# A change to a kernel

A Trainium2 kernel in raw Bass. Each change is traced through the code before it is run; then its result is given, and at the end why.

## The inputs

From the reference program:

~~~python
kernel_name = 'mk_flamingo_gated_d1_seqx_r4_30bc59'
~~~

The reference program's inputs, by name, type and shape:

~~~text
x: float32 [32, 112, 512]
ctx_2048: float32 [32, 375, 512]
mask_BxS2_bk0: bool [32, 375]
g_xattn: float32 [1]
g_ffn: float32 [1]
L0_ffn_Wg: float32 [512, 8]
L0_ffn_W: float32 [8, 512, 512]
L0_ffn_b: float32 [8, 512]
~~~

## The kernel

This version passes the check below. Parts that the changes do not touch are left out, as marked.

~~~python
from contextlib import ExitStack
import concourse.bass as bass
from concourse import mybir
F32 = mybir.dt.float32
F32R = mybir.dt.float32r
BF16 = mybir.dt.bfloat16
I32 = mybir.dt.int32
U32 = mybir.dt.uint32
U8 = mybir.dt.uint8
ALU = mybir.AluOpType
ACT = mybir.ActivationFunctionType
AX = mybir.AxisListType
P = 128
EPS = 1e-5
MASKED = -float(2**104)
TURN = 4
class Stage:
    def __init__(self, eng, name, shift):
        self.eng, self.reg = eng, eng.alloc_register(name)
        eng.reg_mov(self.reg, TURN + shift + 1)
    def number(self, j):
        return j.at + 1 if j.turn is None else self.eng.snap(self.reg)
    def begin(self, j):
        if j.turn is not None:
            self.eng.reg_add(self.reg, self.reg, 1)
class Count:
    def __init__(self, at, turn=None):
        self.at, self.turn = at, turn
    def plus(self, n):
        return Count(self.at + n, self.turn)
    def times(self, factor, more=0):
        if self.turn is None:
            return factor * self.at + more
        return self.turn * (factor * TURN) + (factor * self.at + more)
    def rounds(self, slots):
        if self.turn is None:
            return self.at // slots
        return self.turn * (TURN // slots) + self.at // slots
    def slot(self, slots):
        return self.at % slots
    def at_least(self, n):
        least = self.at if self.turn is None else TURN + self.at
        assert self.turn is None or least >= n
        return least >= n
    def within(self, n):
        return self.turn is not None or 0 <= self.at < n
def loop_end(last):
    return (last - 4) // TURN * TURN
def run(eng, first, last, body, loop_from=TURN):
    loop_to = loop_end(last)
    for n in range(first, loop_from):
        body(Count(n))
    with eng.Fori(loop_from // TURN, loop_to // TURN) as turn:
        for at in range(TURN):
            body(Count(at, turn))
    for n in range(loop_to, last):
        body(Count(n))
def build(nc, x, ctx, mask, g_attn, g_ffn, w_gate, w_exp, b_exp, out):
    B, S, D = x.shape
    M = ctx.shape[1]
    E = w_gate.shape[1]
    N = B * S
    KC = D // P
    MC = 3
    MP = M // MC
    ME = M + M % 2
    SCALE = 1.0 / float(D) ** 0.5
    REGION = 4096
    TILES = (N + E * (P - 1)) // P
    TAIL = loop_end(B + 2)
    SNAP = TAIL - 2
    EARLY = -(-(SNAP * S - E * (P - 1)) // P) // TURN * TURN
    NO_TOKEN = N
    LIST = E * REGION + P
    FILL = 64
# ... lines 76 to 78 left out
    mid = nc.dram_tensor("mid_rows", (N + 1, D), F32, kind="Internal").ap()
    mask_rows = nc.dram_tensor("mask_rows", (B, M), BF16, kind="Internal").ap()
    lst = nc.dram_tensor("token_list", (LIST, 4), F32, kind="Internal").ap()
    with ExitStack() as stack:
        def sb(name, shape, dt=F32):
            return stack.enter_context(nc.sbuf_tensor(name, shape, dt))
        def ps(name):
            return stack.enter_context(nc.psum_tensor(name, [P, 512], F32))
        def sem(name):
            return stack.enter_context(nc.semaphore(name))
# ... lines 89 to 91 left out
        before = sb("before", [P, P], BF16)
# ... lines 93 to 194 left out
        def weights_of(j):
            return prT_last if j.turn is None and j.at == B - 1 else prT
        def read_out_of(j):
            return read_last_ps if j.turn is None and j.at == B - 1 else read_ps
        y_ps = score_ps
        gate_ld, wg_ld, b_ld, mask_ld = sem("gate_ld"), sem("wg_ld"), sem("b_ld"), sem("mask_ld")
        w_ld = [sem(f"w_ld{i}") for i in range(2)]
        w_hi_ok, w_lo_ok = sem("w_hi_ok"), sem("w_lo_ok")
        x_ld = [sem(f"x_ld{i}") for i in range(4)]
        ctx_ld = [sem(f"ctx_ld{i}") for i in range(4)]
# ... lines 205 to 236 left out
        CONSTS = 16
        block = stack.enter_context(nc.Block())
        def make_map(eng, step, ok, late, part):
            tiles = TILES - EARLY if late else EARLY
            first = EARLY if late else 0
            if part == 1:
                step(eng.tensor_copy(til[:, :], til_i[:, :]))
                step(eng.tensor_tensor(jump[:, :], done[:, 1:E + 1], til[:, :], ALU.subtract))
                step(eng.tensor_tensor(left[:, :], til[:, :], done[:, 0:E], ALU.subtract))
            elif part == 2:
                step(eng.tensor_scalar(jump[:, :], jump[:, :], float(P), float(REGION), ALU.mult, ALU.add))
                step(eng.tensor_tensor(cum3[:, :, :], upto[:, :, :],
                                       left[:, :].rearrange("o (f e) -> o f e", f=1).to_broadcast([1, E, E]), ALU.mult))
                step(eng.tensor_reduce(cum[:, :], cum3[:, :, :], AX.X, ALU.add))
            elif part == 3:
                step(eng.tensor_tensor(past[:, 0:tiles, :], tile_no[:, 0:tiles, :],
                                       cum[:, :].rearrange("o (f e) -> o f e", f=1).to_broadcast([1, tiles, E]), ALU.is_ge))
                step(eng.tensor_reduce(t_exp[:, 0:tiles], past[:, 0:tiles, :], AX.X, ALU.add))
            elif part == 4:
                step(eng.tensor_tensor(past_jump[:, 0:tiles, :], past[:, 0:tiles, :],
                                       jump[:, :].rearrange("o (f e) -> o f e", f=1).to_broadcast([1, tiles, E]), ALU.mult))
                step(eng.tensor_reduce(t_jump[:, 0:tiles], past_jump[:, 0:tiles, :], AX.X, ALU.add))
            else:
                if late:
                    step(eng.tensor_scalar(first_row[:, :], done[:, 0:1], float(P), None, ALU.mult))
                    step(eng.tensor_scalar(t_jump[:, 0:tiles], t_jump[:, 0:tiles], first_row[:, :], None, ALU.add))
                step(eng.tensor_tensor(t_base[:, 0:tiles], tile_row[:, 0:tiles], t_jump[:, 0:tiles], ALU.add))
                eng.tensor_scalar(tile_base[:, first:first + tiles], t_base[:, 0:tiles], float(E * REGION), None,
                                  ALU.min).then_inc(ok, 1)
                eng.tensor_scalar(tile_expert[:, first:first + tiles], t_exp[:, 0:tiles], float(E - 1), None,
                                  ALU.min).then_inc(ok, 1)
                if not late:
                    step(eng.tensor_scalar(cum_cut[:, 1:E + 1], cum[:, :], float(EARLY), None, ALU.min))
                    eng.tensor_tensor(done[:, 0:E], cum_cut[:, 1:E + 1], cum_cut[:, 0:E], ALU.subtract).then_inc(ok, 1)
        @block.sync
        def _(sp):
            def load(j):
                sp.dma_start(x_sb[:, j.slot(4), :], x_rows[bass.ds(j.times(S), S), :]).then_inc(x_ld[j.slot(4)], 16)
                sp.dma_start(ctx_sb[0:MP, j.slot(4), :, :],
                             ctx[bass.ds(j.times(1), 1), :, :].rearrange("o (c p) d -> p (o c) d", c=MC)
                             ).then_inc(ctx_ld[j.slot(4)], 16)
            def load_mask(j):
                sp.dma_start(mask_row[:, j.slot(4), :], mask_rows[bass.ds(j.times(1), 1), :]
                             ).then_inc(mask_in[j.slot(4)], 16)
            def load_w(w):
                sp.dma_start(w_raw[:, w.slot(2), :], w_exp[bass.ds(w.times(P), P), :]).then_inc(w_ld[w.slot(2)], 16)
# ... lines 283 to 310 left out
            def batch(i):
                if i.plus(2).within(B):
                    sp.wait_ge(w_lo_ok, i.times(1, 1))
                    load_w(i.plus(2))
                sp.wait_ge(x2_ok, i.times(1, 1))
                sp.dma_start(mid[bass.ds(i.times(S), S), :], x2[:, :]).then_inc(mid_st[i.slot(2)], 16)
                if i.plus(4).within(B):
                    load(i.plus(4))
                    load_mask(i.plus(4))
            run(sp, 0, B - 2, batch)
            def load_list(t):
                base = sp.value_load(tile_base[0:1, bass.ds(t.times(1), 1)], min_val=0, max_val=LIST - P)
                if t.at_least(4):
                    sp.wait_ge(take_ok, t.times(1, -3))
                sp.dma_start(li[:, bass.ds(t.times(1), 1), :].rearrange("p o c -> p (o c)"), lst[bass.ds(base, P), :]
                             ).then_inc(list_ld[t.slot(4)], 16)
# ... lines 327 to 344 left out
        def _(pool):
# ... lines 346 to 360 left out
            def split(w):
                pool.tensor_tensor(w_lo[:, bass.ds(w.times(D), D)], w_raw[:, w.slot(2), :],
                                   w_hi[:, bass.ds(w.times(D), D)].bitcast(F32), ALU.subtract).then_inc(w_lo_ok, 1)
            def stats1(j):
                a = j.slot(2)
                if j.at_least(2):
                    pool.wait_ge(xn_ok, j.times(1, -1))
                pool.wait_ge(mv1_ok, j.times(1, 1))
                pool.tensor_tensor(ve1[:, a, 0:1], mv1[:, a, 1:2], eps[0:S, :], ALU.add).then_inc(ve1_ok, 1)
                pool.tensor_tensor(ve1[:, a, 1:2], mv1[:, a, 0:1], minus[0:S, :], ALU.mult).then_inc(ve1_ok, 1)
                pool.wait_ge(ve1_ok, j.times(2, 1))
                pool.tensor_tensor(ln1[:, a, 0:1], ve1[:, a, 0:1], half[0:S, :], ALU.pow).then_inc(rs1_ok, 1)
                pool.wait_ge(ve1_ok, j.times(2, 2))
                pool.wait_ge(rs1_ok, j.times(1, 1))
                pool.tensor_tensor(ln1[:, a, 1:2], ve1[:, a, 1:2], ln1[:, a, 0:1], ALU.mult).then_inc(nm1_ok, 1)
            def name(j):
                b = j.slot(4)
                if j.at_least(4):
                    pool.wait_ge(list_st[b], j.rounds(4) * 16)
                pool.tensor_copy(pay[:, b, 0:1], token_ids[0:S, bass.ds(j.times(1), 1)]).then_inc(id_ok, 1)
# ... lines 381 to 393 left out
            def file(j):
                now = filing.number(j)
                pool.wait_ge(pos_ok, now)
                pool.wait_ge(scale_ok, now)
                filing.begin(j)
                pool.indirect_dma_start(lst, bass.IndirectOffsetOnAxis(pos[:, j.slot(4):j.slot(4) + 1], 0),
                                        pay[:, j.slot(4), :], None).then_inc(list_st[j.slot(4)], 16)
# ... lines 401 to 420 left out
            def late_constants():
                pool.memset(b_pick[:, :, :], 0.0).then_inc(pick_ok, 1)
                for i in range(3):
                    pool.wait_ge(pick_ok, i + 1)
                    pool.affine_select(out=b_pick[:, :, :], in_=b_pick[:, :, :], compare_op=ALU.not_equal, fill=1.0,
                                       base=-E * i, pattern=[[-1, E], [0, P]], channel_multiplier=1).then_inc(pick_ok, 1)
                pool.memset(unused[:, :, :], 0.0).then_inc(fill_ok, 1)
                pool.wait_ge(fill_ok, 1)
                pool.memset(unused[:, :, 0:1], float(NO_TOKEN)).then_inc(fill_ok, 1)
            def batch(i):
# ... lines 431 to 437 left out
                if at in (B - 1, B + 1):
                    tile(Count(-2 if at == B - 1 else 1))
                if i.plus(-2).within(B):
                    if i.plus(-2).at == 0 and i.turn is None:
# ... lines 442 to 464 left out
            def scatter(t):
                b = t.slot(4)
                now = scattering.number(t)
                pool.wait_ge(put_ok, now)
                pool.wait_ge(y_ok, now)
                scattering.begin(t)
                pool.indirect_dma_start(out, bass.IndirectOffsetOnAxis(put[:, b:b + 1], 0), res[:, b, :], None,
                                        bounds_check=N - 1, oob_is_err=False).then_inc(out_st[b], 16)
            def tile(i):
                if i.plus(4).within(TILES):
                    gather(i.plus(4))
                if i.within(TILES):
                    scatter(i)
            def batch_and_tiles(i):
                batch(i)
                at = i.at if i.turn is None else 0
                if at == B - 2:
                    tile(Count(-4))
                    tile(Count(-3))
                if at == B:
                    tile(Count(-1))
                    tile(Count(0))
            run(pool, -3, B + 2, batch_and_tiles)
            pool.wait_ge(zero_st, 16)
            for s in range(2):
                pool.wait_ge(mid_st[s], 16 * (B // 2))
            run(pool, 2, TILES, tile)
        @block.scalar
        def _(act):
            act.wait_ge(gate_ld, 32)
            act.activation(gate_th[:, :], gate_in[:, :], ACT.Tanh).then_inc(th_ok, 1)
            def ctx_part(j, k):
                act.wait_ge(ctxT_mm, j.times(4, k + 1))
                if k == 0 and j.at_least(1):
                    act.wait_ge(score_mm, j.times(1))
                act.activation(ctxT_hi[:, k, 0:M], ctx_ps[k % 2][:, 0:M], ACT.Copy).then_inc(ctxT_hi_ok, 1)
            def tile(t):
                act.wait_ge(rnT_mm, t.times(1, 1))
                if t.at_least(2):
                    act.wait_ge(y_mm, t.times(1, -1))
                act.activation(rnT_hi[:, t.slot(2), :], row_ps[t.slot(2)][:, :], ACT.Copy).then_inc(rnT_hi_ok, 1)
            def weights(j):
                a = j.slot(2)
                act.wait_ge(nbias_ok, j.times(1, 1))
                if j.at_least(1):
                    act.wait_ge(prT_mm, j.times(1))
                if j.at_least(2):
                    act.wait_ge(rinv_ok, j.times(1, -1))
                act.activation(pr[:, :], score_ps[a][0:S, 0:M], ACT.Exp, bias=nbias[:, a:a + 1], scale=SCALE,
                               accum_out=psum_row[:, a:a + 1]).then_inc(pr_ok, 1)
            def turned_weights(j):
                act.wait_ge(prT_mm, j.times(1, 1))
                if j.at_least(1) and weights_of(j) is prT:
                    act.wait_ge(read_mm, j.times(1))
                act.activation(weights_of(j)[:, :, :].rearrange("p c s -> p (c s)"), prob_ps[0:MP, 0:MC * S], ACT.Copy
                               ).then_inc(prT_ok, 1)
            def turned_x(j):
                act.wait_ge(xnT_mm, j.times(1, 1))
                if j.at_least(1):
                    act.wait_ge(score_mm, j.times(1))
                act.activation(xnT_hi[:, :, :].rearrange("p k s -> p (k s)"), xT_ps[:, 0:KC * S],
                               ACT.Copy).then_inc(xnT_hi_ok, 1)
            def apply1(j):
                a = j.slot(2)
                act.wait_ge(nm1_ok, j.times(1, 1))
                if j.at_least(1):
                    act.wait_ge(xnT_mm, j.times(1))
                act.activation(xn[:, :], x_sb[:, j.slot(4), :], ACT.Identity, bias=ln1[:, a, 1:2],
                               scale=ln1[:, a, 0:1]).then_inc(xn_ok, 1)
            def batch(i):
                at = i.at if i.turn is None else 0
                ahead, soon, gated = i.plus(1), i.plus(2), i.plus(-1)
                if at in (B, B + 1):
                    tile(Count(0 if at == B else 2))
                if at == B - 2:
                    turned_weights(i)
                if soon.within(B):
                    apply1(soon)
                j = i.plus(-2)
                if j.within(B):
                    act.wait_ge(lsh_ok, j.times(1, 1))
                    act.activation(lexp[:, :], lsh[:, j.slot(2), :], ACT.Exp,
                                   accum_out=lsum[:, j.slot(2):j.slot(2) + 1]).then_inc(lsum_ok, 1)
                if i.within(B) and at < B - 2:
                    turned_weights(i)
                if soon.within(B):
                    ctx_part(soon, 0)
                    ctx_part(soon, 1)
                if at == B:
                    tile(Count(1))
                if at == B - 2:
                    weights(ahead)
                if gated.within(B):
                    act.wait_ge(xn2T_mm, gated.times(1, 1))
                    if gated.at_least(1):
                        act.wait_ge(lg_mm, gated.times(1))
                    act.activation(xn2T[:, :, :].rearrange("p k s -> p (k s)"), x2T_ps[:, 0:KC * S], ACT.Copy
                                   ).then_inc(xn2T_ok, 1)
                if soon.within(B):
                    if at != -2:
                        turned_x(soon)
                    ctx_part(soon, 2)
                if ahead.within(B):
                    act.wait_ge(w_ld[ahead.slot(2)], ahead.rounds(2) * 16 + 16)
                if soon.within(B):
                    ctx_part(soon, 3)
                    if at == -2:
                        turned_x(soon)
                if ahead.within(B):
                    if at == B - 2:
                        turned_weights(ahead)
                    act.activation(w_hi[:, bass.ds(ahead.times(D), D)], w_raw[:, ahead.slot(2), :], ACT.Copy
                                   ).then_inc(w_hi_ok, 1)
                    if at != B - 2:
                        weights(ahead)
            run(act, -2, B + 2, batch)
            run(act, 3, TILES, tile)
        @block.vector
        def _(dve):
            dve.wait_ge(mask_ld, 16)
            dve.tensor_scalar(mask_add[:, :], mask_u8[:, :], -1.0, -MASKED, ALU.add, ALU.mult).then_inc(mask_ok, 1)
            dve.tensor_reduce(any_valid[:, :], mask_u8[:, :], AX.X, ALU.max).then_inc(mask_ok, 1)
            aggregating1 = Stage(dve, "aggregating1", 3)
            aggregating2 = Stage(dve, "aggregating2", -1)
            def stats1(j):
                a = j.slot(2)
                dve.wait_ge(x_ld[j.slot(4)], j.rounds(4) * 16 + 16)
                dve.bn_stats(st1[:, a, :], x_sb[:, j.slot(4), :]).then_inc(st1_ok, 1)
            def aggregate1(j):
                a = j.slot(2)
                now = aggregating1.number(j)
                if j.at_least(2):
                    dve.wait_ge(nm1_ok, j.times(1, -1))
                dve.wait_ge(st1_ok, now)
                aggregating1.begin(j)
                dve.bn_aggr(mv1[:, a, :], st1[:, a, :]).then_inc(mv1_ok, 1)
            def which_valid():
                dve.wait_ge(mask_ok, 2)
                dve.wait_ge(const, 7)
                dve.tensor_scalar(any_diag[:, :], ident[0:B, 0:B], any_valid[:, :], None, ALU.mult).then_inc(any_ok, 1)
                dve.wait_ge(valid_mm, 1)
                dve.wait_ge(th_ok, 1)
                dve.tensor_scalar(gv[:, :], valid_ps, gate_th[:, 0:1], None, ALU.mult).then_inc(gv_ok, 1)
            def split_biases():
                dve.wait_ge(b_ld, 16)
                dve.tensor_copy(b_part[0][:, :], b_raw).then_inc(b_ok, 1)
                dve.wait_ge(b_ok, 1)
                dve.tensor_tensor(b_rest[0], b_raw, b_part[0][:, :], ALU.subtract).then_inc(b_ok, 1)
                dve.wait_ge(b_ok, 2)
                dve.tensor_copy(b_part[1][:, :], b_rest[0]).then_inc(b_ok, 1)
                dve.wait_ge(b_ok, 3)
                dve.tensor_tensor(b_rest[1], b_rest[0], b_part[1][:, :], ALU.subtract).then_inc(b_ok, 1)
                dve.wait_ge(b_ok, 4)
                dve.tensor_copy(b_part[2][:, :], b_rest[1]).then_inc(b_ok, 1)
                dve.wait_ge(gv_ok, 1)
                dve.wait_ge(const, 11)
                dve.wait_ge(acc_ok, 1)
            def residual(j):
                a = j.slot(2)
                if j.at_least(1):
                    before = j.plus(-1)
                    dve.wait_ge(mid_st[before.slot(2)], before.rounds(2) * 16 + 16)
                dve.wait_ge(rscale_ok, j.times(1, 1))
                dve.wait_ge(read_mm, j.times(1, 1))
                dve.scalar_tensor_tensor(x2[:, :], read_out_of(j)[0:S, :], rscale[:, a:a + 1], x_sb[:, j.slot(4), :],
                                         ALU.mult, ALU.add).then_inc(x2_ok, 1)
            def stats2(j):
                dve.wait_ge(x2_ok, j.times(1, 1))
                dve.bn_stats(st2[:, j.slot(2), :], x2[:, :]).then_inc(st2_ok, 1)
            def aggregate2(j):
                now = aggregating2.number(j)
                if j.at_least(2):
                    dve.wait_ge(rs2_ok, j.times(1, -1))
                dve.wait_ge(st2_ok, now)
                aggregating2.begin(j)
                dve.bn_aggr(mv2[:, j.slot(2), :], st2[:, j.slot(2), :]).then_inc(mv2_ok, 1)
            def choose(j, part):
                a = j.slot(2)
                if part == 0:
                    dve.wait_ge(lg_mm, j.times(1, 1))
                    dve.tensor_reduce(lmax[:, :], lg_ps, AX.X, ALU.max).then_inc(lmax_ok, 1)
                elif part == 1:
                    dve.wait_ge(lmax_ok, j.times(1, 1))
                    if j.at_least(2):
                        dve.wait_ge(lsum_ok, j.times(1, -1))
                    dve.tensor_scalar(lsh[:, a, :], lg_ps, lmax[:, :], None, ALU.subtract).then_inc(lsh_ok, 1)
                elif part == 2:
                    dve.wait_ge(lsh_ok, j.times(1, 1))
                    dve.scalar_tensor_tensor(key[:, :], lsh[:, a, :], 0.0, rev[0:S, :], ALU.is_ge, ALU.mult
                                             ).then_inc(key_ok, 1)
                elif part == 3:
                    dve.wait_ge(key_ok, j.times(1, 1))
                    dve.tensor_reduce(kmax[:, :], key[:, :], AX.X, ALU.max).then_inc(kmax_ok, 1)
                else:
                    dve.wait_ge(kmax_ok, j.times(1, 1))
                    dve.tensor_scalar(hot[:, a, :], key[:, :], kmax[:, :], None, ALU.is_equal).then_inc(hot_ok, 1)
            def place(j):
                a, b = j.slot(2), j.slot(4)
                dve.wait_ge(rank_mm, j.times(1, 1))
                dve.tensor_tensor(posm[:, :], rank_ps, hot[:, a, :], ALU.mult).then_inc(posm_ok, 1)
                dve.tensor_tensor(acc[0:S, :], acc[0:S, :], hot[:, a, :], ALU.add).then_inc(acc_ok, 1)
                dve.wait_ge(lsum_ok, j.times(1, 1))
                dve.reciprocal(linv[:, :], lsum[:, a:a + 1]).then_inc(linv_ok, 1)
                dve.wait_ge(posm_ok, j.times(1, 1))
                dve.tensor_reduce(pos_f[:, :], posm[:, :], AX.X, ALU.add).then_inc(posf_ok, 1)
                dve.wait_ge(id_ok, j.times(1, 1))
                dve.wait_ge(linv_ok, j.times(1, 1))
                dve.tensor_scalar(pay[:, b, 1:2], linv[:, :], gate_th[0:S, 1:2], None, ALU.mult
                                  ).then_inc(scale_ok, 1)
                dve.wait_ge(posf_ok, j.times(1, 1))
                dve.tensor_copy(pos[:, b:b + 1], pos_f[:, :]).then_inc(pos_ok, 1)
            def take_rows(t):
                dve.wait_ge(list_ld[t.slot(4)], t.rounds(4) * 16 + 16)
                if t.at_least(4):
                    dve.wait_ge(row_ld[t.slot(4)], t.rounds(4) * 16)
                dve.tensor_copy(take[:, t.slot(4):t.slot(4) + 1],
                                li[:, bass.ds(t.times(1), 1), 0:1].rearrange("p o c -> p (o c)")).then_inc(take_ok, 1)
            def tile(i):
                t = i.plus(4)
                if t.within(TILES):
                    take_rows(t)
                t = i.plus(1)
                if t.within(TILES):
                    dve.wait_ge(rnT_mm, t.times(1, 1))
                    if t.at_least(2):
                        dve.wait_ge(y_mm, t.times(1, -1))
                    dve.wait_ge(rnT_hi_ok, t.times(1, 1))
                    dve.tensor_tensor(rnT_lo[:, t.slot(2), :], row_ps[t.slot(2)][:, :],
                                      rnT_hi[:, t.slot(2), :].bitcast(F32), ALU.subtract).then_inc(rnT_ok, 1)
                t = i.plus(2)
                if t.within(TILES):
                    dve.wait_ge(row_ld[t.slot(4)], t.rounds(4) * 16 + 16)
                    if t.at_least(2):
                        dve.wait_ge(rnT_mm, t.times(1, -1))
                    dve.tensor_scalar(rn[:, t.slot(2), :], rows[:, t.slot(4), :],
                                      li[:, bass.ds(t.times(1), 1), 3:4].rearrange("p o c -> p (o c)"),
                                      li[:, bass.ds(t.times(1), 1), 2:3].rearrange("p o c -> p (o c)"),
                                      ALU.subtract, ALU.mult).then_inc(rn_ok, 1)
                t = i
                if t.within(TILES):
                    b = t.slot(4)
                    if t.at_least(4):
                        dve.wait_ge(out_st[b], t.rounds(4) * 16)
                    dve.tensor_copy(put[:, b:b + 1], li[:, bass.ds(t.times(1), 1), 0:1].rearrange("p o c -> p (o c)")
                                    ).then_inc(put_ok, 1)
                    dve.wait_ge(y_mm, t.times(1, 1))
                    dve.scalar_tensor_tensor(res[:, b, :], y_ps[t.slot(2)][:, :],
                                             li[:, bass.ds(t.times(1), 1), 1:2].rearrange("p o c -> p (o c)"),
                                             rows[:, b, :], ALU.mult, ALU.add).then_inc(y_ok, 1)
            early_steps, late_steps = [0], [0]
            def early_step(ins):
                early_steps[0] += 1
                ins.then_inc(early_map_step, 1)
                dve.wait_ge(early_map_step, early_steps[0])
            def late_step(ins):
                late_steps[0] += 1
                ins.then_inc(late_map_step, 1)
                dve.wait_ge(late_map_step, late_steps[0])
            def read_counts(late):
                dve.wait_ge(count_mm, late + 1)
                dve.wait_ge(prT_ok, B if late else TAIL + 1)
                dve.tensor_scalar(cnt_i[:, :], count_ps, float(P - 1) if late else 0.0, None, ALU.add
                                  ).then_inc(count_ok, 1)
                dve.wait_ge(count_ok, 2 * late + 1)
                dve.tensor_scalar(til_i[:, :], cnt_i[:, :], 7, None, ALU.arith_shift_right).then_inc(count_ok, 1)
            def batch_and_tiles(i):
                at = i.at if i.turn is None else 0
                batch(i)
                if at == TAIL:
                    dve.wait_ge(count_ok, 2)
                    make_map(dve, early_step, early_map_ok, 0, 1)
                if at == TAIL + 1:
                    for part in range(2, 6):
                        make_map(dve, early_step, early_map_ok, 0, part)
                if at == B - 2:
                    tile(Count(-4))
                if at == B:
                    tile(Count(0))
            def apply2(j):
                dve.wait_ge(rs2_ok, j.times(1, 1))
                if j.at_least(1):
                    dve.wait_ge(xn2T_mm, j.times(1))
                dve.tensor_scalar(xn2[:, :], x2[:, :], mv2[:, j.slot(2), 0:1], pay[:, j.slot(4), 2:3],
                                  ALU.subtract, ALU.mult).then_inc(xn2_ok, 1)
            def low_part(j, k):
                dve.wait_ge(ctxT_hi_ok, j.times(4, k + 1))
                dve.tensor_tensor(ctxT_lo[:, k, 0:M], ctx_ps[k % 2][:, 0:M], ctxT_hi[:, k, 0:M].bitcast(F32), ALU.subtract
                                  ).then_inc(ctxT_ok, 1)
            def greatest(j):
                a = j.slot(2)
                dve.wait_ge(score_mm, j.times(1, 1))
                dve.tensor_reduce(nmax[:, a:a + 1], score_ps[a][0:S, 0:M], AX.X, ALU.max, negate=True
                                  ).then_inc(max_ok, 1)
            def exp_bias(j):
                a = j.slot(2)
                dve.wait_ge(max_ok, j.times(1, 1))
                if j.at_least(2):
                    dve.wait_ge(pr_ok, j.times(1, -1))
                dve.tensor_scalar(nbias[:, a:a + 1], nmax[:, a:a + 1], SCALE, None, ALU.mult).then_inc(nbias_ok, 1)
            def batch(i):
                at = i.at if i.turn is None else 0
                read, gated, soon, later = i.plus(-1), i.plus(-2), i.plus(2), i.plus(3)
                a = i.slot(2)
                if read.within(B):
                    residual(read)
                if at == B:
                    dve.wait_ge(w_lo_ok, B)
                    tile(Count(-1))
                if gated.within(B):
                    choose(gated, 0)
                if read.within(B):
                    stats2(read)
                if gated.within(B):
                    choose(gated, 1)
                if i.within(B):
                    dve.wait_ge(pr_ok, i.times(1, 1))
                    dve.reciprocal(rinv[:, a:a + 1], psum_row[:, a:a + 1]).then_inc(rinv_ok, 1)
                if read.within(B):
                    aggregate2(read)
                if gated.within(B):
                    choose(gated, 2)
                if i.within(B):
                    dve.wait_ge(rinv_ok, i.times(1, 1))
                    dve.tensor_tensor(rscale[:, a:a + 1], rinv[:, a:a + 1], gv[0:S, bass.ds(i.times(1), 1)], ALU.mult
                                      ).then_inc(rscale_ok, 1)
                if gated.within(B):
                    choose(gated, 3)
                    choose(gated, 4)
                if at == B - 1:
                    tile(Count(-3))
                    dve.wait_ge(w_lo_ok, B - 1)
                    tile(Count(-2))
                if at == TAIL:
                    read_counts(0)
                if i.plus(1).within(B) and at != -1:
                    greatest(i.plus(1))
                if read.within(B):
                    apply2(read)
                if i.plus(1).within(B) and at != -1:
                    exp_bias(i.plus(1))
                if soon.within(B):
                    low_part(soon, 0)
                    low_part(soon, 1)
                if at == B + 1:
                    tile(Count(1))
                if gated.within(B):
                    place(gated)
                if soon.within(B) and at != -2:
                    turned_x(soon)
                if soon.within(B):
                    low_part(soon, 2)
                if later.within(B) and at != -1:
                    stats1(later)
                if soon.within(B):
                    low_part(soon, 3)
                if at == -1:
                    greatest(Count(0))
                    stats1(later)
                    exp_bias(Count(0))
                if soon.within(B) and at == -2:
                    turned_x(soon)
                if later.within(B):
                    aggregate1(later)
                if at == -3:
                    which_valid()
                if at == -1:
                    split_biases()
            def turned_x(j):
                dve.wait_ge(xnT_hi_ok, j.times(1, 1))
                dve.tensor_tensor(xnT_lo[:, :, :].rearrange("p k s -> p (k s)"), xT_ps[:, 0:KC * S],
                                  xnT_hi[:, :, :].rearrange("p k s -> p (k s)").bitcast(F32), ALU.subtract
                                  ).then_inc(xnT_ok, 1)
            run(dve, -3, B + 2, batch_and_tiles)
            for n in range(2, 2 * TURN):
                tile(Count(n))
                if n == 2:
                    read_counts(1)
                    dve.wait_ge(count_ok, 4)
                    dve.wait_ge(early_map_ok, 3)
                if n < 7:
                    make_map(dve, late_step, late_map_ok, 1, n - 1)
            run(dve, 2 * TURN, TILES, tile, loop_from=2 * TURN)
        @block.tensor
        def _(pe):
            def ctx_turn(j, k, gated=None):
                if k == 0:
                    pe.wait_ge(ctx_ld[j.slot(4)], j.rounds(4) * 16 + 16)
                if k >= 2 or j.at_least(1):
                    pe.wait_ge(ctxT_ok, j.times(4, k - 1))
                for c in range(MC):
                    last = pe.transpose(ctx_ps[k % 2][:, c * MP:(c + 1) * MP],
                                        ctx_sb[0:MP, j.slot(4), c, k * P:(k + 1) * P], ident[0:MP, 0:MP])
                    if c == MC - 1:
                        last.then_inc(ctxT_mm, 1)
                    if gated is not None:
                        gate(gated, c)
            def x_turn(j):
                pe.wait_ge(xn_ok, j.times(1, 1))
                for k in range(KC):
                    last = pe.transpose(xT_ps[:, k * S:(k + 1) * S], xn[:, k * P:(k + 1) * P],
                                        ident[0:S, 0:S])
                last.then_inc(xnT_mm, 1)
            def x2_turn(j):
                pe.wait_ge(xn2_ok, j.times(1, 1))
                for k in range(KC):
                    last = pe.transpose(x2T_ps[:, k * S:(k + 1) * S], xn2[:, k * P:(k + 1) * P],
                                        ident[0:S, 0:S])
                last.then_inc(xn2T_mm, 1)
            def gate(j, k):
                if k == 0:
                    pe.wait_ge(xn2T_ok, j.times(1, 1))
                    if j.at_least(1):
                        pe.wait_ge(posm_ok, j.times(1))
                last = pe.matmul(lg_ps, xn2T[:, k, :], wg_sb[:, k, :], start=(k == 0), stop=(k == KC - 1))
                if k == KC - 1:
                    last.then_inc(lg_mm, 1)
            def scores(j):
                a = j.slot(2)
                pe.wait_ge(xnT_ok, j.times(1, 1))
                pe.wait_ge(ctxT_ok, j.times(4, 4))
                for k in range(KC):
                    pe.matmul(score_ps[a][0:S, 0:ME], xnT_hi[:, k, :], ctxT_hi[:, k, :], start=(k == 0), stop=False)
                    pe.matmul(score_ps[a][0:S, 0:ME], xnT_lo[:, k, :], ctxT_hi[:, k, :], start=False, stop=False)
                    pe.matmul(score_ps[a][0:S, 0:ME], xnT_hi[:, k, :], ctxT_lo[:, k, :], start=False, stop=False)
                pe.wait_ge(mask_in[j.slot(4)], j.rounds(4) * 16 + 16)
                pe.matmul(score_ps[a][0:S, 0:M], ones_bf[0:1, 0:S], mask_row[0:1, j.slot(4), :],
                          start=False, stop=True).then_inc(score_mm, 1)
            def turn_weights(j):
                pe.wait_ge(pr_ok, j.times(1, 1))
                for c in range(MC):
                    last = pe.transpose(prob_ps[0:MP, c * S:(c + 1) * S], pr[:, c * MP:(c + 1) * MP],
                                        ident[0:S, 0:S])
                last.then_inc(prT_mm, 1)
            def ranks(j):
                a = j.slot(2)
                pe.wait_ge(hot_ok, j.times(1, 1))
                pe.wait_ge(acc_ok, j.times(1, 1))
                pe.matmul(rank_ps, ones_bf[:, 0:S], acc[:, :], start=True, stop=False)
                pe.matmul(rank_ps, before[0:S, 0:S], hot[:, a, :], start=False, stop=True).then_inc(rank_mm, 1)
            def read_out(j, c):
                a = j.slot(2)
                if c == 0:
                    pe.wait_ge(prT_ok, j.times(1, 1))
                    if j.at_least(1) and read_out_of(j) is read_ps:
                        pe.wait_ge(x2_ok, j.times(1))
                last = pe.matmul(read_out_of(j)[0:S, :], weights_of(j)[:, c, :], ctx_sb[0:MP, j.slot(4), c, :],
                                 start=(c == 0), stop=(c == MC - 1))
                if c == MC - 1:
                    last.then_inc(read_mm, 1)
            def tile(i):
                if i.turn is None and i.at == 0:
                    pe.wait_ge(early_map_ok, 2)
                if i.within(TILES):
                    expert = pe.value_load(tile_expert[0:1, bass.ds(i.times(1), 1)], min_val=0, max_val=E - 1)
                t = i.plus(1)
                if t.within(TILES):
                    a = t.slot(2)
                    pe.wait_ge(rn_ok, t.times(1, 1))
                    if t.at_least(2):
                        pe.wait_ge(rnT_ok, t.times(1, -1))
                    for k in range(KC):
                        last = pe.transpose(row_ps[a][:, k * P:(k + 1) * P], rn[:, a, k * P:(k + 1) * P], ident[:, :])
                    last.then_inc(rnT_mm, 1)
                t = i
                if t.within(TILES):
                    a = t.slot(2)
                    pe.wait_ge(rnT_ok, t.times(1, 1))
                    if t.at_least(2):
                        pe.wait_ge(y_ok, t.times(1, -1))
                    if t.turn is None and t.at < 2:
                        pe.wait_ge(x2_ok, B)
                    for k in range(KC):
                        chunk = bass.ds(expert * (KC * D) + k * D, D)
                        hi, lo = rnT_hi[:, a, k * P:(k + 1) * P], rnT_lo[:, a, k * P:(k + 1) * P]
                        pe.matmul(y_ps[a][:, :], hi, w_hi[:, chunk], start=(k == 0), stop=False)
                        pe.matmul(y_ps[a][:, :], lo, w_hi[:, chunk], start=False, stop=False)
                        pe.matmul(y_ps[a][:, :], hi, w_lo[:, chunk], start=False, stop=False)
                    pe.matmul(y_ps[a][:, :], b_pick[:, bass.ds(expert, 1), :].rearrange("q o p -> q (o p)"), b_rows[:, :],
                              start=False, stop=True).then_inc(y_mm, 1)
            def count():
                pe.matmul(count_ps, ones_bf[0:S, 0:1], acc[0:S, :], start=True, stop=True).then_inc(count_mm, 1)
            def batch(i):
                if i.turn is None and i.at == B:
                    pe.wait_ge(w_lo_ok, B)
                    pe.wait_ge(pick_ok, 4)
                    pe.wait_ge(b_mv, 48)
                    tile(Count(0))
                if i.turn is None and i.at == B + 1:
                    tile(Count(1))
                at = i.at if i.turn is None else 0
                scored, now, turned, gated = i.plus(1), i, i.plus(2), i.plus(-1)
                if at == -1:
                    ctx_turn(turned, 0)
                    ctx_turn(turned, 1)
                if at == B - 2:
                    pe.wait_ge(xnT_ok, B)
                    turn_weights(now)
                if scored.within(B):
                    scores(scored)
                if at == TAIL:
                    pe.wait_ge(acc_ok, SNAP + 1)
                    count()
                if at == TAIL + 1:
                    pe.wait_ge(count_ok, 1)
                if now.within(B) and at < B - 2:
                    turn_weights(now)
                if turned.within(B) and at != -1:
                    ctx_turn(turned, 0)
                    ctx_turn(turned, 1)
                if at == B - 1:
                    for c in range(MC):
                        read_out(now, c)
                    tile(Count(-1))
                if at == B - 2:
                    read_out(now, 0)
                    read_out(now, 1)
                if i.plus(-2).within(B):
                    ranks(i.plus(-2))
                if now.within(B) and at < B - 2:
                    read_out(now, 0)
                if gated.within(B):
                    x2_turn(gated)
                if turned.within(B):
                    if at != -2:
                        x_turn(turned)
                    ctx_turn(turned, 2)
                    ctx_turn(turned, 3, gated if gated.within(B) else None)
                    if at == -2:
                        x_turn(turned)
                if at == B - 2:
                    read_out(now, 2)
                    turn_weights(scored)
                if gated.within(B):
                    for k in range(MC if turned.within(B) else 0, KC):
                        gate(gated, k)
                if now.within(B) and at < B - 2:
                    read_out(now, 1)
                if now.within(B) and at < B - 2:
                    read_out(now, 2)
            pe.wait_ge(const, 7)
            if ME > M:
                pe.wait_ge(pad_ok, 2)
            pe.wait_ge(any_ok, 1)
            pe.matmul(valid_ps, ones[0:B, :], any_diag[:, :], start=True, stop=True).then_inc(valid_mm, 1)
            for n in range(-2, 0):
                batch(Count(n))
            pe.wait_ge(const, CONSTS - 3)
            pe.wait_ge(wg_ld, 16)
            pe.wait_ge(gv_ok, 1)
            run(pe, 0, B + 2, batch)
            tile(Count(2))
            pe.wait_ge(acc_ok, B + 1)
            count()
            for t in range(3, 2 * TURN):
                tile(Count(t))
            pe.wait_ge(late_map_ok, 2)
            run(pe, 2 * TURN, TILES, tile, loop_from=2 * TURN)
_INS = ["x", "ctx_2048", "mask_BxS2_bk0", "g_xattn", "g_ffn", "L0_ffn_Wg", "L0_ffn_W", "L0_ffn_b"]
def kernel(**inputs):
    import numpy as _np
    import concourse.bacc as _bacc
    from concourse import mybir as _mybir
    from concourse.bass_utils import run_bass_kernel_spmd as _run
    nc = _bacc.Bacc("TRN2", target_bir_lowering=False, num_devices=1)
    arrays, args = {}, []
    for name in _INS:
        a = _np.ascontiguousarray(inputs[name])
        if name == "L0_ffn_W":
            a = a.reshape(-1, a.shape[-1])
        arrays[f"in_{name}"] = a
        args.append(nc.dram_tensor(f"in_{name}", a.shape, _mybir.dt.from_np(a.dtype), kind="ExternalInput").ap())
    b, s, d = inputs["x"].shape
    out = nc.dram_tensor("out_rows", (b * s, d), _mybir.dt.float32, kind="ExternalOutput").ap()
    build(nc, *args, out)
    r = _run(nc, [arrays], core_ids=[0])
    return r.results[0]["out_rows"].reshape(b, s, d)
~~~

## The check

Each version is built for the chip and then run in the instruction-level simulator with its race detector on. The run must end, and the outputs must be finite and agree with the reference within bounds. A version can fail by a data race, a semaphore race, a deadlock, NaN or inf, wrong values, a read of memory that it has not written, or a refusal by the build. The simulator fills memory that was never written with NaN and refuses most reads of bytes that still belong to an earlier tile. The race detector takes semaphore waits and drains, with what follows from them, as order. Queue order serves between TensorE's matmuls and transposes, except in the row-tile case below; on another engine it does not order a compute instruction's write after an earlier compute instruction's read, whatever the distance. It also counts as data races, when nothing orders them, two engines on one PSUM bank and 32-partition quadrant, reads included; two matmuls from different row tiles of one tiling mode into one bank and quadrant; and two Pool instructions in which different Q7 cores both read or both write the same 16 partitions, the cores being counted from each operand's start partition. A wait on an engine's compute instruction covers its earlier compute instructions. Most reads of SBUF or PSUM bytes last written under another tensor's name are refused, padding included.

## Change 1, to the kernel above

~~~diff
--- before.py
+++ after.py
@@ -790,10 +790,6 @@
                 if gated.within(B):
                     choose(gated, 3)
                     choose(gated, 4)
-                if at == B - 1:
-                    tile(Count(-3))
-                    dve.wait_ge(w_lo_ok, B - 1)
-                    tile(Count(-2))
                 if at == TAIL:
                     read_counts(0)
                 if i.plus(1).within(B) and at != -1:
@@ -807,6 +803,10 @@
                     low_part(soon, 1)
                 if at == B + 1:
                     tile(Count(1))
+                if at == B - 1:
+                    tile(Count(-3))
+                    dve.wait_ge(w_lo_ok, B - 1)
+                    tile(Count(-2))
                 if gated.within(B):
                     place(gated)
                 if soon.within(B) and at != -2:
@@ -974,7 +974,6 @@
                 if at == B - 1:
                     for c in range(MC):
                         read_out(now, c)
-                    tile(Count(-1))
                 if at == B - 2:
                     read_out(now, 0)
                     read_out(now, 1)
@@ -984,6 +983,8 @@
                     read_out(now, 0)
                 if gated.within(B):
                     x2_turn(gated)
+                if at == B - 1:
+                    tile(Count(-1))
                 if turned.within(B):
                     if at != -2:
                         x_turn(turned)
~~~

### Trace

1. The diff, hunk by hunk.
 - Vector hunks 1 and 2, at `at == B - 1`: `tile(Count(-3))`, `dve.wait_ge(w_lo_ok, B - 1)` and `tile(Count(-2))` move from before `greatest`/`apply2` to just before `place(gated)`. They touch `take`, `li`, `rows`, `rn`, `list_ld`, `row_ld`, `take_ok`, `rn_ok`.
 - Tensor hunks 1 and 2, at `at == B - 1`: `tile(Count(-1))` moves from after `read_out` to after `ranks` and `x2_turn`. It touches `rn`, `row_ps[0]`, `rn_ok`, `rnT_mm`.

2. What the Vector block does. `tile(Count(-3))` has t = 1 from `i.plus(4)`: `take_rows(1)` waits `list_ld[1]` at 16, writes `take[:, 1:2]` and brings `take_ok` to 2. The -2 and -1 candidates are outside. `tile(Count(-2))` runs `take_rows(2)` (`take_ok` 3), then for t = 0 waits `row_ld[0]` at 16 and writes `rn` slot 0, so `rn_ok` becomes 1. `tile(Count(-4))`, at the end of trip B - 2, gave `take_ok` 1.

3. What the block passes over. At i = B - 1: read = B - 2, gated = B - 3, while `i.plus(1)`, `soon` and `later` are outside. `greatest`, `exp_bias` and `low_part` drop out. `TAIL` is at most B - 2, so `read_counts(0)` does not run here. Only `apply2(B - 2)` changes sides. Its wait is `dve.wait_ge(rs2_ok, j.times(1, 1))`, that is `rs2_ok >= B - 1`; its other wait, `xn2T_mm >= B - 2`, belongs to the previous trip's `x2_turn`.

4. Tensor queue: can the new order close a loop with Vector? The new order at B - 1 is `ranks(B - 3)`, `x2_turn(B - 2)` on `xn2_ok >= B - 1`, then the row transposes on `rn_ok >= 1`, then `gate(B - 2)`. Vector now issues `apply2(B - 2)`, then `rn` slot 0, then `place(B - 3)` on `rank_mm >= B - 2`. Tensor waits for `xn2_ok` and `rn_ok` in the order in which Vector raises them, and `ranks(B - 3)` comes before both waits. `ranks` needs `hot_ok` from `choose`, still earlier. No cycle lies between these two.

5. `row_ps[0]`: which reader follows? ScalarE `tile(Count(0))` in trip B and Vector `tile(Count(-1))` in trip B both wait `rnT_mm >= 1`, which is attached to the last transpose. The bank's declaration is left out, so an alias cannot be ruled out by a printed line; Tensor matmuls and transposes among themselves keep queue order, except in the row-tile case.

6. Pool: who consumes `take_ok` 2 and 3? `batch_and_tiles` has, after `batch(i)` at `at == B - 2`, `tile(Count(-4))` and `tile(Count(-3))`. Pool's `tile` calls `gather(i.plus(4))`, so these are `gather(0)` and `gather(1)`. The body of `gather` is left out; its index must be the row numbers that `take_rows` writes, so `gather(1)` has to be held until `take_ok` is 2. In trip B - 1, `tile(Count(-2))` likewise issues `gather(2)`, needing 3.

7. Is Pool also the producer of what `apply2` waits for? `rs2_ok` is raised on no printed queue: not by sync's printed part, ScalarE, Vector or Tensor. The matching `rs1_ok` is raised by Pool in `stats1`, whose `ALU.pow` is there, and Pool's `pay` holds the scale column 2:3 that `apply2` reads. So the raise sits in Pool's left-out `stats2`. It needs `mv2` of B - 2, which Vector produces by `aggregate2(read)` in trip B - 1. Pool runs over the same trips, `run(pool, -3, B + 2, batch_and_tiles)`, starting at -3 as the Vector's `later = i.plus(3)` needs; the fitting call is `stats2(i.plus(-1))`, inside Pool's `batch(B - 1)`. That call is not printed.

8. Following that order. Pool reaches the end of trip B - 2 and stops in `gather(1)` until `take_ok >= 2`. Vector in trip B - 1 completes `aggregate2(B - 2)`, then stops in `apply2(B - 2)` until `rs2_ok >= B - 1`. The raise of `rs2_ok` to B - 1 lies behind `gather(1)` on Pool. The raise of `take_ok` to 2 now lies behind `apply2` on Vector. Neither moves. The Trainium skill calls the GpSimd and VectorE queues strict FIFO, so neither can step past its blocked instruction.

9. Did the earlier order have this loop? There `take_rows(1)` and `take_rows(2)` preceded `apply2`; Pool was released from `gather(1)`, went on to trip B - 1 and raised `rs2_ok`. The loop is made by the move. Even the second consumer, `gather(2)` near the head of Pool's trip B - 1, could hold it if `stats2` came after it.

10. The moved `w_lo_ok >= B - 1` wait still stands before `tile(Count(-2))`, so the `rn` write loses no order.

11. Weighing. The Tensor move is consistent with Vector's new order. The fault expected first is a Pool/Vector standstill: `gather(1)` against `apply2(B - 2)`, on every schedule if `stats2(B - 2)` sits in Pool's trip B - 1. Only an unprinted earlier placement of that call would avert it. The forecast is a deadlock.

Verdict before the run: it deadlocks (chance of passing: 17 in 100).

### Result

The version deadlocked.

~~~text
DeadlockException: Deadlock detected!
simulate(): machine quiescent with 21 timeline(s) still parked — deadlock:
  Core 0: DVE waits for PL, PL waits for DVE.
  The program has branches, so an instruction said to be still to come may never run.
  Core 0: DVE is stuck at I-2669 (EventSemaphore, just before kernel.py:747): rs2_ok (Sem179) is 30 and must be >= 31. PL I-1151 (TensorTensor, kernel.py:391) would add 1, but comes 5 instructions after I-1143, where PL is stuck; 1 more instruction would add to it.
  Core 0: PL is stuck at I-1143 (RegisterMove, just before kernel.py:463): take_ok (Sem20
~~~

## Trying a fix

Step 8 found this loop. DVE's `rs2_ok` at 30, needing 31, is `apply2(B - 2)` with B = 32; PL's `take_ok` wait is likely in a `gather`, its count cut off. Both `take_rows(1)` and `take_rows(2)` must precede `apply2`, covering `gather(1)` and `gather(2)` alike.

~~~diff
--- before.py
+++ after.py
@@ -682,5 +682,5 @@
             def tile(i):
                 t = i.plus(4)
-                if t.within(TILES):
+                if t.within(TILES) and (i.turn is not None or i.at != -2):
                     take_rows(t)
                 t = i.plus(1)
@@ -795,4 +795,7 @@
                 if i.plus(1).within(B) and at != -1:
                     greatest(i.plus(1))
+                if at == B - 1:
+                    tile(Count(-3))
+                    take_rows(Count(2))
                 if read.within(B):
                     apply2(read)
@@ -805,5 +808,4 @@
                     tile(Count(1))
                 if at == B - 1:
-                    tile(Count(-3))
                     dve.wait_ge(w_lo_ok, B - 1)
                     tile(Count(-2))
~~~

`take_ok` now reaches 3 before Vector waits for `rs2_ok`, so either gather can go. `tile(Count(-2))` skips its own `take_rows`, so the total of `take_ok` is unchanged. The `rn` write stays after `apply2`, matching Tensor's moved row transposes. `take_rows(2)` no longer stands behind `w_lo_ok`, though `take_rows(1)` never did. A left-out alias of `row_ps[0]` or a hidden order is the remaining risk, and a small one. Chance of passing: 88 in 100.

The patched version passed the check.

The run confirms that the patch lets Vector and Pool pass; the patched version was not run on a chip. It cures the fault, perhaps with more order than needed: "Both `take_rows(1)` and `take_rows(2)` must precede" is too strong, since the second rests on a guess at left-out Pool lines. Given up is having both `take_rows` calls follow `apply2`; the `rn` write still does.

## Why change 1 failed

The rule: on an in-order queue, a raise must not stand behind a wait whose own increment lies behind that raise's consumer on another queue. It comes from the code's waits, with the Trainium skill's strict FIFO for VectorE and GpSimd queues. Before the change, the early place of `tile(Count(-3))` in trip B - 1 protected these lines. A chip would hang too (not run).

The trace in hindsight. The forecast was right, and steps 7 and 8 decided it. Recounted with B = 32, the waits of `apply2(B - 2)` are 31 and, for `xn2T_mm`, 30; the tile indices and `TAIL` = 28 agree.

Steps 6 and 7 rested on the left-out bodies of `gather` and `stats2` and on an inferred call place. The message settles that the raise follows the point where Pool is stuck. Step 9's doubt about `gather(2)` stays open, because the patched version puts `take_rows(2)` before `apply2` as well. The threshold in `gather(1)` remains unprinted. The trace named no second fault, and the run of the patched version showed none.

To carry over. When a block that raises a semaphore is moved later on one in-order queue, take each wait it now stands behind and check whether that wait's increment sits, on another queue, behind a wait that needs the moved raise.
